# A change to a kernel

A Trainium2 kernel in raw Bass. Each change is traced through the code before it is run; then its result is given, and at the end why.

## The inputs

From the reference program:

~~~python
kernel_name = 'mk_lm_tower_d1_tok_ids4096_r4_4f096e'
~~~

The reference program's inputs, by name, type and shape:

~~~text
x: int32 [8, 512]
L0_tok_probs: float32 [8]
L0_tok_E_in: float32 [8, 50257, 32]
L0_tok_W_out: float32 [8, 1024, 32]
L0_attn_in_proj_w: float32 [1024, 4096]
L0_attn_conv_w: float32 [2048, 4]
L0_attn_conv_b: float32 [2048]
L0_attn_x_proj_w: float32 [96, 2048]
L0_attn_dt_proj_w: float32 [2048, 64]
L0_attn_dt_bias: float32 [2048]
L0_attn_A_log: float32 [2048, 16]
L0_attn_D_param: float32 [2048]
L0_attn_out_proj_w: float32 [1024, 2048]
L0_attn_dt_ln_w: float32 [64]
L0_attn_B_ln_w: float32 [16]
L0_attn_C_ln_w: float32 [16]
L0_ffn_W: float32 [1024, 1024]
L0_ffn_b: float32 [1024]
L0_ffn_A: float32 [64, 1024]
L0_ffn_B: float32 [1024, 64]
L0_ffn_gate_w: float32 [4, 1024]
L0_ffn_gate_b: float32 [4]
~~~

## The kernel

This version passes the check below. Parts that the changes do not touch are left out, as marked.

~~~python
from contextlib import ExitStack
import concourse.bass as bass
from concourse import mybir
ALU = mybir.AluOpType
ACT = mybir.ActivationFunctionType
AX = mybir.AxisListType
F32 = mybir.dt.float32
I32 = mybir.dt.int32
P = 128
TB = 4
GT = 4
HB = 2
# ... lines 13 to 15 left out
STEPS = 64
SLOTS = 4 * STEPS
# ... lines 18 to 27 left out
X_SLOT = {4 * (25 + c) + 3: c for c in range(16)}
XP_SLOT = {4 * (29 + 2 * q) + m: (q, m) for q in range(8) for m in range(4)}
BCT_SLOT = 4 * 47 + 3
Z_SLOT = {36: 4, 37: 5, 74: 6, 75: 7, 78: 8, 79: 9, 83: 10, 84: 11, 198: 12, 199: 13, 202: 14, 203: 15,
# ... lines 32 to 40 stand in the diff
A_RS = {4 * (h + 21) + 2: tp for tp, h in HALVES}
A_FL = {4 * (h + 23) + 2: tp for tp, h in HALVES}
# ... lines 43 to 50 stand in the diff
V_S = {4 * h + (42, 80)[half]: (tp, half) for tp, h in HALVES for half in range(2)}
V_M = {4 * (h + 20) + 1: tp for tp, h in HALVES}
V_SC = {4 * (h + 23) + 3: tp for tp, h in HALVES}
V_CH = {4 * (h + 24) + 3: tp for tp, h in HALVES}
V_ADD = {4 * h + (109, 126)[half]: (tp, half) for tp, h in HALVES for half in range(2)}
V_CONV = A_TAP
V_SUM = {slot + 7: gi for slot, gi in D_SLOT.items()}
V_E2, V_NORM, A_NORM, V_SCALE = 16, 4 * 45, 4 * 45 + 2, 4 * 47
P_E2, P_NORM = V_E2 + 5, A_NORM + 4
P_RS = {slot + 4: tp for slot, tp in A_RS.items()}
# ... lines 61 to 68 left out
def by_vector(S, tb):
    return tb < TB - 1 or S % 16 == 15
def ge(eng, sem, value):
    if value <= 0:
        return
    eng.wait_ge(sem, value)
class It:
    def __init__(self, b, nb):
        self.b = b
        self.nb = nb
        self.scan = 0 <= b < nb
        self.behind = 1 <= b <= nb
# ... lines 81 to 90 stand in the diff
            rows += [(slot, bank, (kind, b + 1)) for kind, slot in (("E1", E1_SLOT), ("E3", E3_SLOT)) for bank in "mx"]
            rows += [(E2_SLOT[2 * k], bank, ("E2", b + 1)) for k, bank in enumerate("mx")]
            rows += [(slot, "m", ("X", b + 1, c)) for slot, c in X_SLOT.items()]
            rows += [(min(XP_SLOT), "x", ("XP", b + 1)), (BCT_SLOT, "m", ("B", b + 1))]
# ... lines 95 to 106 stand in the diff
def orders(nb):
# ... lines 108 to 116 stand in the diff
            place[kind, batch, tile] = len(place)
    emptied, dt_before, last = {"m": {}, "x": {}}, {"m": {}, "x": {}}, {"m": None, "x": None}
    count = {"m": 0, "x": 0}
    for banks, key in rows:
        for bank in banks:
            emptied[bank][key] = count[bank]
            if last[bank] is not None and last[bank][0] == "D":
                dt_before[bank][key] = GT * last[bank][1] + last[bank][2] + 1
            last[bank] = key
            if key[0] != "D":
                count[bank] += 1
# ... lines 128 to 131 left out
def build(nc, ids, ein, wout, probs_col, w_in, conv_w, conv_b, wx, dtw, dt_bias, a_log, d_par, ln_w,
          w_o, w_f, ag, bt, gate_b, out):
    NB, L, H = out.shape
    DT = conv_w.shape[1]
    KH = H // P
    R = dtw.shape[0]
    N = a_log.shape[2]
    E = wx.shape[2]
    LR = bt.shape[0] - 1
    NR = ag.shape[2] - LR
    LC = LR + NR
    LH = L // 2
    RANK = 2 * P
    GROUPS = DT // GT
# ... lines 146 to 153 left out
    m_fill, x_fill, m_after_dt, x_after_dt, ring = orders(NB)
    by_place = {place: key for key, place in ring.items()}
    with ExitStack() as ctx:
# ... lines 157 to 160 left out
        def sem(name):
            return ctx.enter_context(nc.semaphore(name))
# ... lines 163 to 190 left out
        cz = sb("cz", [P, 2, 2, L])
        z_st = sb("z_st", [P, 2, 2, L])
# ... lines 193 to 197 left out
        ident = sb("ident", [P, P])
        ones_sb = sb("ones_sb", [P, P])
        zero_sb = sp_tmp[:, 0, 0:P]
        cw_sb = sb("cw_sb", [P, DT, 4])
        cb_sb = sb("cb_sb", [P, DT])
        dtb_sb = sb("dtb_sb", [P, DT])
# ... lines 204 to 229 left out
        hT_ps = psum("hT_ps", [P, 2, L])
        f_ps = psum("f_ps", [P, HB, L])
        m_ps = psum("m_ps", [P, L])
        x_ps = psum("x_ps", [P, L])
        x_bank = (dA_ps[:, 0, :], dA_ps[:, 1, :], hT_ps[:, 0, :], hT_ps[:, 1, :])
        w_loaded = [sem(f"w_loaded{j}") for j in range(4)]
        y_loaded = [sem(f"y_loaded{j}") for j in range(4)]
        m_loaded = [sem(f"m_loaded{j}") for j in range(4)]
        m_stored = [sem(f"m_stored{j}") for j in range(4)]
        chunk_loaded = [sem(f"chunk_loaded{j}") for j in range(3)]
# ... lines 240 to 245 stand in the diff
        xcg_loaded, szg_loaded, dtw_loaded, idx_loaded, lowb_loaded, wf_loaded, bt_loaded = (
            sem(n) for n in ("xcg_loaded", "szg_loaded", "dtw_loaded", "idx_loaded", "lowb_loaded", "wf_loaded", "bt_loaded"))
        low_stored, out_stored, b_stored, bias_stored, consts, consts_w = (
            sem(n) for n in ("low_stored", "out_stored", "b_stored", "bias_stored", "consts", "consts_w"))
        hT_ready, back_mm, dt_mm, o_step, emb_mm, f_step, l3_mm, fl_mm, rt_mm, f_mm, e1_mm, e2_mm, e3_mm, x_mm, z_mm, xp_mm, bct_mm = (
            sem(n) for n in ("hT_ready", "back_mm", "dt_mm", "o_step", "emb_mm", "f_step", "l3_mm", "fl_mm", "rt_mm", "f_mm",
                             "e1_mm", "e2_mm", "e3_mm", "x_mm", "z_mm", "xp_mm", "bct_mm"))
        wt_mm, g_mm, chunk_mm, sums_mm, ag_mm, ag_done, bias_mm, bias_copied = (
            sem(n) for n in ("wt_mm", "g_mm", "chunk_mm", "sums_mm", "ag_mm", "ag_done", "bias_mm", "bias_copied"))
        m_free, x_free, f_free, p_free = sem("m_free"), sem("x_free"), sem("f_free"), sem("p_free")
        scan_done, stt_done, part_scaled, part_added, gate_done, routed, shifted, bc_done, c_copied, dt_done = (
            sem(n) for n in ("scan_done", "stt_done", "part_scaled", "part_added", "gate_done", "routed", "shifted", "bc_done",
                             "c_copied", "dt_done"))
        var1_done, mv2_done, rms_done, rstd1_done, rstd2_done, rrms_done, root_chain, rrms_chain, rstd1_near, rstd2_near, rrms_near, newton = (
            sem(n) for n in ("var1_done", "mv2_done", "rms_done", "rstd1_done", "rstd2_done", "rrms_done", "root_chain", "rrms_chain", "rstd1_near", "rstd2_near",
                             "rrms_near", "newton"))
        dev_done = sem("dev_done")
        e_chain, l_chain, conv_chain, sh_chain, rt_chain, bc_chain = (
            sem(n) for n in ("e_chain", "l_chain", "conv_chain", "sh_chain", "rt_chain", "bc_chain"))
        setup_v, setup_a, setup_p, wp_chain, wpc_ready, g_ready = (
            sem(n) for n in ("setup_v", "setup_a", "setup_p", "wp_chain", "wpc_ready", "g_ready"))
        exp_done, low_scaled, tap_done, silu_done, zsilu_done, sp_chain, sp_done, exp_scores, sums_copied, wt_evac, st_evac = (
            sem(n) for n in ("exp_done", "low_scaled", "tap_done", "silu_done", "zsilu_done", "sp_chain", "sp_done",
                             "exp_scores", "sums_copied", "wt_evac", "st_evac"))
        mul_done, dtu_done, yg_done = (sem(n) for n in ("mul_done", "dtu_done", "yg_done"))
# ... lines 271 to 276 stand in the diff
                    step(It(b, NB), s)
        @block.sync
        def _(sp):
            def load_w(bb, pos, src):
                j, prev = pos % 4, pos - 4
                if prev < 0 and bb == 0:
                    sp.wait_ge(sums_mm, 2)
                elif prev % 24 < 16:
                    ge(sp, o_step, 32 * bb + 16 * (prev // 24) + prev % 24 + 1)
                else:
                    ge(sp, f_step, 16 * bb + 8 * (prev // 24) + prev % 24 - 16 + 1)
                sp.dma_start(w_ring[:, j, :], src).then_inc(w_loaded[j], 16)
# ... lines 289 to 295 left out
            def load_m(kind, batch, tile):
                place = ring[kind, batch, tile]
                j = place % 4
                if place >= 4:
                    kind_before, batch_before, tile_before = by_place[place - 4]
                    sp.wait_ge(x_mm if kind_before == "X" else z_mm, 16 * batch_before + tile_before + 1)
                if batch == 0 and tile % 4 == 0:
                    for part in (2 * (tile // 4), 2 * (tile // 4) + 1):
                        part += 0 if kind == "X" else 8
                        sp.wait_ge(m_stored[part % 4], 16 * (part // 4 + 1))
                sp.dma_start(m_ring[:, j, :], m_dram[tile if kind == "X" else 16 + tile]).then_inc(m_loaded[j], 16)
            def load_chunk(c, after):
                ge(sp, chunk_mm, after)
                sp.dma_start(chunks[chunk_at[c]][:, :, :], w_in[4 * c:4 * c + 4].rearrange("e p d -> p e d")) \
                    .then_inc(chunk_loaded[chunk_at[c]], 16)
            def load_dtw(gn):
                ge(sp, dt_mm, 4 * gn)
                gi = gn % GROUPS
                sp.dma_start(dtw_sb[0:R, :], dtw[:, gi * L:(gi + 1) * L]).then_inc(dtw_loaded, 16)
# ... lines 315 to 322 stand in the diff
            def load_szg(b, g, pair):
                sp.wait_ge(z_stored[pair], 16 * (4 * b + g + 1))
                sp.dma_start(szg[:, :, :], sz_dram[b:b + 1, 4 * g + 2 * pair:4 * g + 2 * pair + 2, :, :]
                              .rearrange("o i p t -> p (o i) t")).then_inc(szg_loaded, 16)
            def load_idx(bn):
                for tb in range(TB):
                    ge(sp, low_loaded[tb], 16 * bn)
# ... lines 330 to 335 stand in the diff
                        if kp >= 0:
                            load_w(bb, 24 * tp + 8 * half + kp, w_o[8 * half + kp])
                            load_y(bb, tp, half, kp)
                        elif half == 0:
                            ge(sp, emb_mm, 4 * bb + 2 * tp)
                            sp.wait_ge(low_stored, 16 * (bb + 1))
                            sp.dma_start(lowTb[:, :, :, :].rearrange("p b k t -> p (b k t)"),
                                         low_dram[bb, :, tp * L:(tp + 1) * L]).then_inc(lowb_loaded, 16)
                    if it.behind and slot in W_SLOT and W_SLOT[slot][3] == 0:
                        tp, half, k, m = W_SLOT[slot]
# ... lines 346 to 353 stand in the diff
                        half = SUMS_SLOT[slot][0]
                        if half:
                            sp.wait_ge(sums_mm, 1)
                        else:
                            sp.wait_ge(chunk_mm, 16)
                        sp.dma_start(w_ring[:, :, :], w_f[4 * half:4 * half + 4].rearrange("k p c -> p k c")).then_inc(wf_loaded, 16)
# ... lines 360 to 378 left out
                if n == 2 and (it.scan if g else it.scan_before):
                    gp, by = (g - 1) % GROUPS, it.b if g else it.b - 1
                    sp.wait_ge(yg_done, 4 * (G - 1) + 2)
                    sp.nop(nofuse=True)
                    load_szg(by, gp, 1)
            for dst, src in ((wout_sb, wout), (pc_sb, probs_col)):
                sp.dma_start(dst[:], src).then_inc(consts_w, 16)
            load_idx(0)
            for c in range(3):
                load_chunk(c, 0)
            for dst, src in ((a_sb[:], a_log), (cw_sb[:], conv_w), (cb_sb[:], conv_b), (dtb_sb[:], dt_bias), (d_sb[:], d_par),
                             (lnw_sb[:, 0:R], ln_w[:, 0:R]), (lnw_sb[:, R + 1:E + 1], ln_w[:, R:E]), (gb_sb[:], gate_b),
                             (wx_sb[:], wx), (ag_sb[:], ag), (bt_sb[0:LR, :], bt[0:LR, :])):
                sp.dma_start(dst, src).then_inc(consts, 16)
            load_idx(1)
            load_chunk(3, 2)
# ... lines 395 to 408 stand in the diff
            nc.gpsimd.memset(zero_sb, 0.0).then_inc(setup_p, 1)
            pool.wait_ge(setup_p, 1)
            nc.gpsimd.affine_select(out=ident[:, :], in_=zero_sb, compare_op=ALU.not_equal, fill=1.0, base=0,
# ... lines 412 to 459 left out
            def second_root(bb, tp):
                at = 2 * bb + tp
                pool.wait_ge(rstd2_near, at + 1)
# ... lines 463 to 465 left out
                pool.wait_ge(rstd2_done, at + 1)
# ... lines 467 to 518 left out
        def _(pe):
            def weights_turned():
# ... lines 521 to 523 left out
                for q, bank in enumerate(banks):
                    for hk in (2 * q, 2 * q + 1):
                        for k in range(2):
                            mm = nc.tensor.transpose(bank[:, ((hk % 2) * 2 + k) * P:((hk % 2) * 2 + k + 1) * P],
                                                     wpc[:, k, hk * P:(hk + 1) * P], ident[:, :])
                    mm.then_inc(wt_mm, 1)
            def gram():
                pe.wait_ge(wt_evac, 4)
                for k in range(2):
                    for hk in range(KH):
                        mm = nc.tensor.matmul(m_ps[:, k * RANK:(k + 1) * RANK], wpcT[:, hk, k * P:(k + 1) * P], wpcT[:, hk, :],
# ... lines 535 to 541 left out
            def x_empty(key):
                if key in x_after_dt:
                    pe.wait_ge(dt_done, x_after_dt[key])
                else:
                    ge(pe, x_free, x_fill[key])
            def dense_sums(half, m):
# ... lines 548 to 551 left out
                mm = nc.tensor.matmul(f_ps[:, half, :], ones_sb[:, :], w_ring[:, m // 2, (m % 2) * L:(m % 2 + 1) * L],
# ... lines 553 to 555 left out
            def score_sums():
                pe.wait_ge(sums_copied, 1)
                for k in range(KH):
                    mm = nc.tensor.matmul(f_ps[:, 0, 0:LC], ones_sb[:, :], ag_sb[:, k, :], start=(k == 0), stop=(k == KH - 1))
                mm.then_inc(ag_mm, 1)
            def fold_rows(c, k, hk):
# ... lines 562 to 565 left out
                mm = nc.tensor.matmul(f_ps[:, k, :].rearrange("p (e d) -> p e d", e=4), wpcT[:, hk, k * P:(k + 1) * P],
# ... lines 567 to 569 left out
            def states_transposed(it, s, tb):
# ... lines 571 to 581 left out
                for i in range(GT):
                    mm = nc.tensor.transpose(hT_ps[:, tb % 2, i * P:(i + 1) * P],
                                             h_sb[:, s % 2, i, tb * P:(tb + 1) * P], ident[:, :])
                mm.then_inc(hT_ready, 1)
            def y_back(it, s, half):
                G = GROUPS * it.b + s // 16
                for i in (2 * half, 2 * half + 1):
# ... lines 589 to 592 left out
                    for tb in range(TB):
                        mm = nc.tensor.transpose(hT_ps[:, i % 2, tb * P:(tb + 1) * P], y_acc[:, tb, i * P:(i + 1) * P],
                                                 ident[:, :])
                    mm.then_inc(back_mm, 1)
            def dt_raw(gn, g, i):
# ... lines 598 to 603 left out
                bank = x_ps if dt_in_x(g, i) else m_ps
                nc.tensor.matmul(bank[:, :], dtw_sb[:, i * P:(i + 1) * P], dtB[0:R + 1, :], start=True, stop=True) \
                    .then_inc(dt_mm, 1)
            def out_rows(bb, tp, half, kp, m):
                i, tb = m // 2, m % 2
                if kp < 0:
# ... lines 610 to 616 left out
                    mm = nc.tensor.matmul(f_ps[:, tb, :], lowTb[:, tb, i, :], wout_sb[:, i, half * L:(half + 1) * L],
# ... lines 618 to 627 left out
                mm = nc.tensor.matmul(f_ps[:, tb, :], y_ring[:, j, i, tb * P:(tb + 1) * P],
# ... lines 629 to 631 left out
            def rows_turned(bb, tp, j):
                tb = j // 2
                pe.wait_ge(f_free, f_fill(bb, tp, F_T + max(j - 1, 0)))
                for k in range(4):
                    hk = 4 * (j % 2) + k
                    mm = nc.tensor.transpose(f_ps[:, j % 2, k * P:(k + 1) * P], res[:, tb, hk * P:(hk + 1) * P], ident[:, :])
                mm.then_inc(l3_mm, 1)
            def rank_scores(bb, tp, m):
# ... lines 640 to 643 left out
                for k in range(4 * (m % 2), 4 * (m % 2) + 4):
                    mm = nc.tensor.matmul(x_ps[:, tb * LC:(tb + 1) * LC], h2nT[:, k, tb * P:(tb + 1) * P],
# ... lines 646 to 648 left out
            def dense_rows(bb, tp, half, k, m):
# ... lines 650 to 656 left out
                mm = nc.tensor.matmul(f_ps[:, tb, :], h2nT[:, 2 * k + i, tb * P:(tb + 1) * P],
                                      w_ring[:, j, i * L:(i + 1) * L], start=(k == 0 and i == 0), stop=False)
                if m == 3:
                    mm.then_inc(f_step, 1)
            def mask_turned(bb, tp):
# ... lines 662 to 664 left out
                for tb in range(HB):
                    mm = nc.tensor.transpose(m_ps[0:LR + 2, tb * P:(tb + 1) * P], xm[:, tb, :], ident[:, :])
                mm.then_inc(rt_mm, 1)
            def low_rank_rows(bb, tp, half):
                if half == 0:
                    pe.wait_ge(m_free, m_fill["T", bb, tp] + 1)
                    if bb == 0 and tp == 0:
                        pe.wait_ge(bt_loaded, 16)
                for tb in range(HB):
                    mm = nc.tensor.matmul(f_ps[:, tb, :], xmT[:, tb * P:(tb + 1) * P], bt_sb[:, half * L:(half + 1) * L],
                                          start=False, stop=True)
                mm.then_inc(f_mm, 1)
            def low_turned(ba, kind, ready):
                m_empty((kind, ba))
                x_empty((kind, ba))
                for tb in range(TB):
                    bank = m_ps if tb < 2 else x_ps
                    for k in range(2):
                        mm = nc.tensor.transpose(bank[:, ((tb % 2) * 2 + k) * P:((tb % 2) * 2 + k + 1) * P],
                                                 low[:, tb, k * P:(k + 1) * P], ident[:, :])
                mm.then_inc(ready, 1)
# ... lines 686 to 689 left out
            def low_normed(ba):
                pe.wait_ge(low_scaled, ba + 1)
                low_turned(ba, "E3", e3_mm)
            def low_gram(ba, tb):
# ... lines 694 to 696 left out
                bank = m_ps if tb < 2 else x_ps
                for k in range(2):
                    mm = nc.tensor.matmul(bank[:, (tb % 2) * RANK:(tb % 2 + 1) * RANK], lowT[:, ba % 2, tb, k, :], g_sb[:, k, :],
                                          start=(k == 0), stop=(k == 1))
                if tb == TB - 1:
                    mm.then_inc(e2_mm, 1)
            def in_rows(kind, batch, tile, bank, done):
                place = ring[kind, batch, tile]
                j = place % 4
                pe.wait_ge(m_loaded[j], 16 * (place // 4 + 1))
                for k in range(2):
                    mm = nc.tensor.matmul(bank, m_ring[:, j, k * P:(k + 1) * P], lowT[:, batch % 2, :, k, :],
                                          start=(k == 0), stop=(k == 1))
                mm.then_inc(done, 1)
# ... lines 711 to 713 left out
            def z_rows(bz, tile):
                if tile % 2:
                    x_empty(("Z", bz, tile))
                    in_rows("Z", bz, tile, x_ps[:, :], z_mm)
                else:
                    m_empty(("Z", bz, tile))
                    in_rows("Z", bz, tile, m_ps[:, :], z_mm)
            def xp_rows(ba, q, tb):
                if tb == 0:
                    pe.wait_ge(silu_done, 8 * ba + q + 1)
# ... lines 724 to 730 stand in the diff
                    mm.then_inc(xp_mm, 1)
            def bc_turned(ba):
                pe.wait_ge(bc_done, ba + 1)
                m_empty(("B", ba))
                for k in range(TB):
                    mm = nc.tensor.transpose(m_ps[0:R + 1 + N, k * P:(k + 1) * P], bcn[:, k, 0:R + 1 + N], ident[:, :])
                mm.then_inc(bct_mm, 1)
            def fill(it, slot):
# ... lines 739 to 759 left out
                if it.ahead:
# ... lines 761 to 764 left out
                    if slot == E3_SLOT:
                        low_normed(ba)
                    if slot in XP_SLOT:
                        xp_rows(ba, *XP_SLOT[slot])
                    if slot in X_SLOT:
# ... lines 770 to 777 stand in the diff
                        dt_raw(GROUPS * it.b + g + 1, g, i)
            def step(it, s):
                back = s % 16 == 0 and (it.scan if s else it.scan_before)
# ... lines 781 to 784 left out
                for tb in range(TB):
                    if it.scan:
                        states_transposed(it, s, tb)
                    if not back:
                        fill(it, 4 * s + tb)
                    elif tb in (1, 2):
                        fill(it, 4 * s + tb + 1)
# ... lines 792 to 797 stand in the diff
            fold(0, 1)
            pe.wait_ge(g_ready, 1)
            low_plain(0)
            fold(1, 0)
            for tb in range(TB):
# ... lines 803 to 835 stand in the diff
            def linked(chain, at, ins):
                ins.then_inc(chain, 1)
                dve.wait_ge(chain, at)
            def accumulate(S, tb):
                n = S % 16
                dve.wait_ge(hT_ready, 4 * S + tb + 1)
                if n == 0:
                    nc.vector.tensor_scalar(y_acc[:, tb, :], hT_ps[:, tb % 2, :], c_now[:, tb, n:n + 1], None, ALU.mult) \
# ... lines 844 to 852 left out
            def gate(it, s, i):
# ... lines 854 to 858 left out
                nc.vector.scalar_tensor_tensor(out=xcg[:, i, :], in0=xcg[:, i, :], scalar=d_sb[:, 4 * gp + i:4 * gp + i + 1],
                                               in1=hT_ps[:, i % 2, :], op0=ALU.mult, op1=ALU.add).then_inc(gate_done, 1)
            def softplus_sum(gn, g, i):
                bank = x_ps if dt_in_x(g, i) else m_ps
# ... lines 863 to 886 left out
            def add_rows(bb, tp, half):
                dve.wait_ge(f_mm, 4 * bb + 2 * tp + half + 1)
                for tb in range(HB):
                    ins = nc.vector.scalar_tensor_tensor(out=res[:, tb, half * L:(half + 1) * L], in0=f_ps[:, tb, :],
                                                         scalar=rstd2[:, tb:tb + 1], in1=res[:, tb, half * L:(half + 1) * L],
                                                         op0=ALU.mult, op1=ALU.add)
# ... lines 893 to 899 stand in the diff
                        out=row[:, j:L], in0=bank[:, 0:L - j], scalar=cw_sb[:, c, 3 - j:4 - j], in1=row[:, j:L],
                        op0=ALU.mult, op1=ALU.add))
                nc.vector.scalar_tensor_tensor(out=row[:, 3:L], in0=bank[:, 0:L - 3], scalar=cw_sb[:, c, 0:1], in1=row[:, 3:L],
                                               op0=ALU.mult, op1=ALU.add).then_inc(done, 1)
            def scores(bb, tp):
                base = 3 * (2 * bb + tp)
                dve.wait_ge(x_free, x_fill["FL", bb, tp] + 1)
# ... lines 907 to 915 left out
            def choose(bb, tp):
# ... lines 917 to 919 left out
                at = [base]
# ... lines 921 to 941 left out
            def project_squares(ba):
                x = x_ps[:, 0:TB * E].rearrange("p (b c) -> p b c", b=TB)
                dve.wait_ge(xp_mm, 8 * ba + 8)
                ge(dve, c_copied, ba)
                nc.vector.tensor_copy(bcn[:, :, 0:R], x[:, :, 0:R]).then_inc(bc_chain, 1)
                nc.vector.tensor_copy(bcn[:, :, R + 1:E + 1], x[:, :, R:E]).then_inc(x_free, 1)
                dve.wait_ge(bc_chain, 3 * ba + 1)
                dve.wait_ge(x_free, x_fill["XP", ba] + 1)
# ... lines 950 to 1023 left out
            dve.wait_ge(consts, 16 * NCONST)
# ... lines 1025 to 1034 left out
        def _(act):
# ... lines 1036 to 1044 left out
            def fold_stored(c, k):
                at = 2 * c + k
                j = at % 4
                act.wait_ge(chunk_mm, at + 1)
                ge(act, m_stored[j], 16 * (at // 4))
                nc.scalar.activation(folded[:, j, :], f_ps[:, k, :], ACT.Copy).then_inc(st_evac, 1)
                act.wait_ge(st_evac, at + 1)
                act.dma_start(m_dram[4 * c:4 * c + 4, :, k * P:(k + 1) * P].rearrange("e p d -> p e d"),
                              folded[:, j, :].rearrange("p (e d) -> p e d", e=4)).then_inc(m_stored[j], 16)
            def softplus_parts(gn, g, i):
                bank, tmp, base = x_ps if dt_in_x(g, i) else m_ps, sp_tmp[:, i % 2, :], 2 * (4 * gn + i)
                act.wait_ge(dt_mm, 4 * gn + i + 1)
                ge(act, dt_done, 4 * gn + i - 1)
                nc.scalar.activation(tmp, bank[:, :], ACT.Abs).then_inc(sp_chain, 1)
                act.wait_ge(sp_chain, base + 1)
                nc.scalar.activation(tmp, tmp, ACT.Exp, scale=-1.0).then_inc(sp_chain, 1)
                act.wait_ge(sp_chain, base + 2)
                nc.scalar.activation(tmp, tmp, ACT.Ln, bias=1.0).then_inc(sp_done, 1)
# ... lines 1063 to 1073 left out
                ge(act, mul_done, 4 * (S - 3))
                act.dma_start(b_row[:, j, :], b_dram[b:b + 1, 0, n * L:(n + 1) * L].to_broadcast([P, L])) \
                    .then_inc(b_loaded[j], 16)
# ... lines 1077 to 1098 stand in the diff
            def z_silu(bz, q):
                act.wait_ge(m_free, m_fill["Z", bz, 2 * q] + 1)
                act.wait_ge(x_free, x_fill["Z", bz, 2 * q + 1] + 1)
                nc.scalar.activation(z_st[:, q % 2, :, :], z_st[:, q % 2, :, :], ACT.Silu).then_inc(zsilu_done, 1)
                nc.scalar.preload_act_table_set(EXP_LN_SET)
                act.wait_ge(zsilu_done, 8 * bz + q + 1)
                act.dma_start(sz_dram[bz:bz + 1, 2 * q:2 * q + 2, :, :].rearrange("o i p t -> p (o i) t"),
                              z_st[:, q % 2, :, :]).then_inc(z_stored[q % 2], 16)
            def scale_part(S):
                tb, b, n = TB - 1, S // STEPS, S % 16
# ... lines 1109 to 1114 left out
                nc.scalar.activation(y_acc[:, tb, :] if n == 0 else y_part[:, :], hT_ps[:, tb % 2, :], ACT.Copy,
                                     scale=c_now[:, tb, n:n + 1]).then_inc(part_scaled, 1)
            def low_copied(ba, half):
                if half == 0:
                    act.wait_ge(e1_mm, ba + 1)
                    ge(act, z_mm, 16 * (ba - 1))
                    nc.scalar.activation(lowT[:, ba % 2, 0:2, :, :], m_ps[:, :].rearrange("p (b k t) -> p b k t", b=2, k=2),
                                         ACT.Copy).then_inc(m_free, 1)
                    return
                nc.scalar.activation(lowT[:, ba % 2, 2:4, :, :], x_ps[:, :].rearrange("p (b k t) -> p b k t", b=2, k=2),
                                     ACT.Copy).then_inc(x_free, 1)
                act.wait_ge(m_free, m_fill["E1", ba] + 1)
                act.wait_ge(x_free, x_fill["E1", ba] + 1)
                act.dma_start(low_dram[ba], lowT[:, ba % 2, :, :, :].rearrange("p b k t -> p (b k t)")).then_inc(low_stored, 16)
            def low_roots(ba):
                act.wait_ge(m_free, m_fill["E2", ba] + 1)
                act.wait_ge(x_free, x_fill["E2", ba] + 1)
# ... lines 1132 to 1134 left out
                nc.scalar.activation(rstd1[:, :], rstd1[:, :], ACT.Exp, scale=-0.5).then_inc(rstd1_near, 1)
# ... lines 1136 to 1142 left out
            def normed_copied(ba, half):
                if half == 0:
                    act.wait_ge(e3_mm, ba + 1)
                    act.wait_ge(low_stored, 16 * (ba + 1))
                    nc.scalar.activation(lowT[:, ba % 2, 0:2, :, :], m_ps[:, :].rearrange("p (b k t) -> p b k t", b=2, k=2),
                                         ACT.Copy).then_inc(m_free, 1)
                    return
                nc.scalar.activation(lowT[:, ba % 2, 2:4, :, :], x_ps[:, :].rearrange("p (b k t) -> p b k t", b=2, k=2),
                                     ACT.Copy).then_inc(x_free, 1)
            def bc_copied(ba):
                act.wait_ge(bct_mm, ba + 1)
                ge(act, b_stored, 16 * ba)
                nc.scalar.activation(dtB[:, :], m_ps[0:R + 1 + N, :], ACT.Copy).then_inc(m_free, 1)
                act.wait_ge(m_free, m_fill["B", ba] + 1)
# ... lines 1157 to 1163 left out
            def rows_scale(bb, tp):
                at = 2 * bb + tp
# ... lines 1166 to 1172 left out
            def project_roots(ba):
                act.wait_ge(rms_done, ba + 1)
                nc.scalar.activation(rms[:, 0, :], rms_sum[:, 0, :], ACT.Ln, scale=1.0 / R, bias=eps_sb[:, 1:2])
                nc.scalar.activation(rms[:, 1:3, :], rms_sum[:, 1:3, :], ACT.Ln, scale=1.0 / N, bias=eps_sb[:, 1:2]).then_inc(rrms_chain, 1)
                act.wait_ge(rrms_chain, ba + 1)
                nc.scalar.activation(rms[:, :, :], rms[:, :, :], ACT.Exp, scale=-0.5).then_inc(rrms_near, 1)
# ... lines 1179 to 1188 left out
            def scores_copied(bb, tp):
                act.wait_ge(fl_mm, 2 * bb + tp + 1)
                ge(act, routed, 2 * bb + tp)
                nc.scalar.activation(fl_sb[:, :, :], x_ps[:, 0:HB * LC].rearrange("p (b c) -> p b c", b=HB),
                                     ACT.Copy).then_inc(x_free, 1)
            def beside(it, slot):
                bb, ba = it.b - 1, it.b + 1
                if it.behind:
# ... lines 1197 to 1207 left out
                    if slot in A_XM:
# ... lines 1209 to 1211 left out
                        nc.scalar.activation(xmT[:, :], m_ps[0:LR + 2, 0:LH], ACT.Copy).then_inc(m_free, 1)
# ... lines 1213 to 1217 left out
                if it.ahead:
# ... lines 1219 to 1228 left out
                    if slot in A_TAP:
                        tap(ba, A_TAP[slot], m_ps[:, :])
                    if slot in A_SILU:
                        q = A_SILU[slot]
                        act.wait_ge(m_free, m_fill["X", ba, 2 * q + 1] + 1)
                        conv_silu(ba, q)
                        nc.scalar.preload_act_table_set(EXP_LN_SET)
                        conv_stored(ba, q)
                    if slot == BCT_SLOT + 6:
                        bc_copied(ba)
# ... lines 1239 to 1253 stand in the diff
                        softplus_parts(GROUPS * it.b + g + 1, g, i)
                if it.b == 0 and slot - 6 in SUMS_SLOT and SUMS_SLOT[slot - 6][1] == KH - 1:
                    sums_kept(SUMS_SLOT[slot - 6][0])
            def step(it, s):
                S, g, n = STEPS * it.b + s, s // 16, s % 16
                G = GROUPS * it.b + g
                for i in range(GT):
                    if i == 1 and 0 <= S - 2 < NB * STEPS and not by_vector(S - 2, TB - 1):
                        scale_part(S - 2)
                    if it.scan:
# ... lines 1264 to 1266 left out
                        if S == 0 and i < 2:
                            act.wait_ge(p_free, 16)
                        nc.scalar.activation(dA_ps[:, i % 2, :], dt_sb[:, g % 2, i, :], ACT.Exp,
                                             scale=a_sb[:, 4 * g + i, n:n + 1]).then_inc(exp_done, 1)
                    beside(it, 4 * s + i)
                if s + 2 < STEPS:
                    if it.scan:
                        b_broadcast(it.b, s + 2)
                elif it.ahead:
                    b_broadcast(it.b + 1, s + 2 - STEPS)
                if n in (2, 4) and (it.scan if g else it.scan_before):
                    gp, p = (g - 1) % GROUPS, n // 2 - 1
                    by = it.b if g else it.b - 1
                    act.wait_ge(yg_done, 4 * (G - 1) + 2 * p + 2)
# ... lines 1281 to 1286 stand in the diff
            low_copied(0, 0)
            low_copied(0, 1)
# ... lines 1289 to 1333 stand in the diff
    import numpy as _np
    import concourse.bacc as _bacc
    from concourse import mybir as _mybir
    from concourse.bass_utils import run_bass_kernel_spmd as _run
    a = {k: _np.asarray(v) for k, v in inputs.items()}
# ... lines 1339 to 1368 left out
~~~

## The check

Each version is built for the chip and then run in the instruction-level simulator with its race detector on. The run must end, and the outputs must be finite and agree with the reference within bounds. A version can fail by a data race, a semaphore race, a deadlock, NaN or inf, wrong values, a read of memory that it has not written, or a refusal by the build. The simulator fills memory that was never written with NaN and refuses most reads of bytes that still belong to an earlier tile.

## Change 1, to the kernel above

~~~diff
--- before.py
+++ after.py
@@ -32,9 +32,11 @@
           248: 0, 249: 1, 252: 2, 253: 3}
 D_AT = ((28, 29, 33, 34), (93, 97, 101, 105), (166, 170, 174, 178), (214, 215, 218, 219))
 D_SLOT = {slot: (g, i) for g in range(4) for i, slot in enumerate(D_AT[g])}
-FOLD_SLOT = {24 * (c - 5) + m: (c, m) for c in (5, 6, 7) for m in range(16)}
-SUMS_SLOT = {72 + 16 * half + m: (half, m) for half in range(2) for m in range(8)}
-AG_SLOT = 104
+Z_FIRST = {36: 0, 37: 1, 40: 2, 41: 3, 66: 4, 67: 5}
+FOLD_AT = {4: 2, 5: 38, 6: 62, 7: 86}
+FOLD_SLOT = {at + m: (c, m) for c, at in FOLD_AT.items() for m in range(16)}
+SUMS_SLOT = {106 + 16 * half + m: (half, m) for half in range(2) for m in range(8)}
+AG_SLOT = 138
 GATHER_AT = 40
 A_O = {4 * h + (40, 78)[half]: (tp, half) for tp, h in HALVES for half in range(2)}
 A_T = {slot + 6: tpj for slot, tpj in T_SLOT.items()}
@@ -43,8 +45,8 @@
 A_EXP = {4 * (h + 24) + 1: tp for tp, h in HALVES}
 A_XM = {4 * (h + 25) + 3: tp for tp, h in HALVES}
 A_OUT = {4 * (h + 32): tp for tp, h in HALVES}
-A_Z = {(slot + 6) % SLOTS: tile for slot, tile in Z_SLOT.items()}
 A_ZS = {3: 0, 67: 1, 78: 2, 82: 3, 99: 4, 131: 5, 223: 6, 233: 7}
+A_ZS_FIRST = {48: 0, 54: 1, 78: 2, 82: 3, 99: 4, 131: 5, 223: 6, 233: 7}
 A_TAP = {4 * (27 + c) + 1: c for c in range(16)}
 A_SILU = {4 * (29 + 2 * q) + 2: q for q in range(8)}
 A_SP = {slot + 5: gi for slot, gi in D_SLOT.items()}
@@ -81,10 +83,14 @@
         self.ahead = b < nb - 1
         self.scan_before = 1 <= b <= nb
         self.ahead2 = b + 2 < nb
-    def z_batch(self, tile):
-        return self.b if tile >= 4 else self.b + 1
-    def z_here(self, tile):
-        return self.scan if tile >= 4 else self.ahead
+    def z_tiles(self):
+        own = {slot: (self.b, tile) for slot, tile in Z_SLOT.items() if tile >= 4} if self.scan else {}
+        if self.b == 0:
+            own = {slot: (b, tile) for slot, (b, tile) in own.items() if tile >= 6}
+            own.update({slot: (0, tile) for slot, tile in Z_FIRST.items()})
+        if self.ahead:
+            own.update({slot: (self.b + 1, tile) for slot, tile in Z_SLOT.items() if tile < 4})
+        return own
     def fills(self):
         b, rows = self.b, []
         if self.ahead:
@@ -95,12 +101,12 @@
         if self.behind:
             rows += [(slot, "m", ("T", b - 1, tp)) for slot, tp in RT_SLOT.items()]
             rows += [(slot, "x", ("FL", b - 1, tp)) for slot, (tp, m) in FL_SLOT.items() if m == 0]
-        rows += [(slot, "mx"[tile % 2], ("Z", self.z_batch(tile), tile)) for slot, tile in Z_SLOT.items() if self.z_here(tile)]
+        rows += [(slot, "mx"[tile % 2], ("Z", bz, tile)) for slot, (bz, tile) in self.z_tiles().items()]
         rows += [(slot, "mx"[dt_in_x(g, i)], ("D", 4 * b + g + 1, i)) for slot, (g, i) in D_SLOT.items()
                  if (self.scan if g < 3 else self.ahead)]
         return sorted(rows)
     def tiles(self):
-        rows = [(slot, "Z", self.z_batch(tile), tile) for slot, tile in Z_SLOT.items() if self.z_here(tile)]
+        rows = [(slot, "Z", bz, tile) for slot, (bz, tile) in self.z_tiles().items()]
         if self.ahead:
             rows += [(slot, "X", self.b + 1, c) for slot, c in X_SLOT.items()]
         return sorted(rows)
@@ -108,9 +114,7 @@
     rows = [("mx", (kind, 0)) for kind in ("E1", "E2", "E3")]
     rows += [("x", ("XP", 0)), ("m", ("B", 0))]
     rows += [("mx"[dt_in_x(3, i)], ("D", 0, i)) for i in range(GT)]
-    rows += [("mx"[tile % 2], ("Z", 0, tile)) for tile in range(4)]
     place = {("X", 0, c): c for c in range(16)}
-    place.update({("Z", 0, tile): 16 + tile for tile in range(4)})
     for b in range(nb + 1):
         rows += [(bank, key) for slot, bank, key in It(b, nb).fills()]
         for slot, kind, batch, tile in It(b, nb).tiles():
@@ -240,6 +244,7 @@
         y_stored = [sem(f"y_stored{j}") for j in range(2)]
         b_loaded = [sem(f"b_loaded{j}") for j in range(4)]
         u_loaded = [sem(f"u_loaded{j}") for j in range(2)]
+        first_stored = [sem(f"first_stored{j}") for j in range(4)]
         cz_stored = [sem(f"cz_stored{j}") for j in range(2)]
         z_stored = [sem(f"z_stored{j}") for j in range(2)]
         low_loaded = [sem(f"low_loaded{j}") for j in range(TB)]
@@ -271,6 +276,8 @@
         NCONST = 11
         before_first = It(-1, NB)
         block = ctx.enter_context(nc.Block())
+        def pair_at(ba, q):
+            return z_st[:, q % 2, :, :] if ba == 0 and q % 4 >= 2 else cz[:, q % 2, :, :]
         def run(step):
             for b in range(NB + 1):
                 for s in range(STEPS):
@@ -315,8 +322,11 @@
                 sp.dma_start(dtw_sb[R:R + 1, :], bias_dram[:, gi * L:(gi + 1) * L]).then_inc(dtw_loaded, 16)
             def load_u(gn, gi, bn):
                 ge(sp, mul_done, 64 * (gn - 1))
-                for j in range(2):
-                    sp.wait_ge(cz_stored[j], 16 * (4 * bn + gi + 1))
+                for q in (2 * gi, 2 * gi + 1):
+                    if bn == 0:
+                        sp.wait_ge(first_stored[q % 4], 16 * (q // 4 + 1))
+                    else:
+                        sp.wait_ge(cz_stored[q % 2], 16 * (4 * (bn - 1) + gi + 1))
                 sp.nop(nofuse=True)
                 sp.dma_start(u_sb[:, gi % 2, :, :], xc_dram[bn:bn + 1, 4 * gi:4 * gi + 4, :, :]
                               .rearrange("o i p t -> p (o i) t")).then_inc(u_loaded[gi % 2], 16)
@@ -330,6 +340,7 @@
                 sp.dma_start(idx[:, :], ids[bn]).then_inc(idx_loaded, 16)
             def step(it, s):
                 bb = it.b - 1
+                z_tiles = it.z_tiles()
                 for slot in range(4 * s, 4 * s + 4):
                     if it.behind and slot in O_SLOT and O_SLOT[slot][3] == 0:
                         tp, half, kp, m = O_SLOT[slot]
@@ -346,8 +357,8 @@
                         load_w(bb, 24 * tp + 16 + 4 * half + k, w_f[4 * half + k])
                     if it.ahead and slot in X_SLOT:
                         load_m("X", it.b + 1, X_SLOT[slot])
-                    if slot in Z_SLOT and it.z_here(Z_SLOT[slot]):
-                        load_m("Z", it.z_batch(Z_SLOT[slot]), Z_SLOT[slot])
+                    if slot in z_tiles:
+                        load_m("Z", *z_tiles[slot])
                     if it.b == 0 and slot in FOLD_SLOT and FOLD_SLOT[slot][1] == 15 and FOLD_SLOT[slot][0] < 7:
                         load_chunk(FOLD_SLOT[slot][0] + 1, 2 * FOLD_SLOT[slot][0] + 2)
                     if it.b == 0 and slot in SUMS_SLOT and SUMS_SLOT[slot][1] == 0:
@@ -395,14 +406,13 @@
             for c in range(4):
                 load_m("X", 0, c)
             load_chunk(4, 6)
-            for c in range(4, 16):
+            for c in range(4, 8):
                 load_m("X", 0, c)
             sp.wait_ge(bias_stored, 16)
             load_dtw(0)
+            for c in range(8, 16):
+                load_m("X", 0, c)
             load_u(0, 0, 0)
-            for tile in range(4):
-                load_m("Z", 0, tile)
-            load_chunk(5, 10)
             run(step)
         @block.gpsimd
         def _(pool):
@@ -724,7 +734,7 @@
                     if q == 0:
                         x_empty(("XP", ba))
                 for c in (2 * q, 2 * q + 1):
-                    mm = nc.tensor.matmul(x_ps[:, tb * E:(tb + 1) * E], cz[:, q % 2, c % 2, tb * P:(tb + 1) * P],
+                    mm = nc.tensor.matmul(x_ps[:, tb * E:(tb + 1) * E], pair_at(ba, q)[:, c % 2, tb * P:(tb + 1) * P],
                                           wx_sb[:, c, :], start=(c == 0 and tb == 0), stop=(c == 15),
                                           skip_group_check=True)
                 if tb == TB - 1:
@@ -770,8 +780,9 @@
                         x_rows(ba, X_SLOT[slot])
                     if slot == BCT_SLOT:
                         bc_turned(ba)
-                if slot in Z_SLOT and it.z_here(Z_SLOT[slot]):
-                    z_rows(it.z_batch(Z_SLOT[slot]), Z_SLOT[slot])
+                z_tiles = it.z_tiles()
+                if slot in z_tiles:
+                    z_rows(*z_tiles[slot])
                 if slot in D_SLOT:
                     g, i = D_SLOT[slot]
                     if it.scan if g < 3 else it.ahead:
@@ -792,6 +803,13 @@
             def fold(c, k):
                 for hk in range(KH):
                     fold_rows(c, k, hk)
+            def x_pair(q):
+                for c in (2 * q, 2 * q + 1):
+                    ge(pe, p_free, c - 3)
+                    in_rows("X", 0, c, x_bank[c % 4], x_mm)
+            def xp_pair(q):
+                for tb in range(TB):
+                    xp_rows(0, q, tb)
             weights_turned()
             gram()
             fold(0, 0)
@@ -803,33 +821,33 @@
                 low_gram(0, tb)
             fold(1, 1)
             fold(2, 0)
+            low_normed(0)
+            pe.wait_ge(consts, 16 * NCONST)
+            x_empty(("XP", 0))
+            nc.tensor.transpose(hT_ps[0:DT, 1, 0:P], dtb_sb[:, :], ident[:, :]).then_inc(bias_mm, 1)
+            x_pair(0)
+            pe.wait_ge(bias_copied, 1)
+            x_pair(1)
             fold(2, 1)
-            low_normed(0)
+            x_pair(2)
+            xp_pair(0)
             fold(3, 0)
+            x_pair(3)
+            xp_pair(1)
             fold(3, 1)
-            pe.wait_ge(m_free, 3)
-            pe.wait_ge(x_free, x_fill["XP", 0])
-            pe.wait_ge(consts, 16 * NCONST)
-            nc.tensor.transpose(hT_ps[0:DT, 1, 0:P], dtb_sb[:, :], ident[:, :]).then_inc(bias_mm, 1)
-            for c in range(16):
-                if c == 3:
-                    pe.wait_ge(bias_copied, 1)
-                if c % 2 == 0 and c >= 4:
-                    for tb in range(TB):
-                        xp_rows(0, c // 2 - 2, tb)
-                ge(pe, p_free, c - 3)
-                in_rows("X", 0, c, x_bank[c % 4], x_mm)
-            for tb in range(TB):
-                xp_rows(0, 6, tb)
-            fold(4, 0)
-            for tb in range(TB):
-                xp_rows(0, 7, tb)
-            fold(4, 1)
+            x_pair(4)
+            xp_pair(2)
+            x_pair(5)
+            xp_pair(3)
+            x_pair(6)
+            xp_pair(4)
+            x_pair(7)
+            xp_pair(5)
+            xp_pair(6)
+            xp_pair(7)
             bc_turned(0)
             for i in range(GT):
                 dt_raw(0, 3, i)
-            for tile in range(4):
-                z_rows(0, tile)
             run(step)
         @block.vector
         def _(dve):
@@ -893,7 +911,7 @@
                 ins.then_inc(f_free, 1)
             def conv(ba, c, bank, done):
                 base = 2 * (16 * ba + c)
-                row = cz[:, (c // 2) % 2, c % 2, :]
+                row = pair_at(ba, c // 2)[:, c % 2, :]
                 dve.wait_ge(tap_done, 16 * ba + c + 1)
                 for j in (1, 2):
                     linked(conv_chain, base + j, nc.vector.scalar_tensor_tensor(
@@ -1077,22 +1095,29 @@
             def tap(ba, c, bank):
                 q = c // 2
                 act.wait_ge(x_mm, 16 * ba + c + 1)
-                if c % 2 == 0:
-                    ge(act, cz_stored[q % 2], 16 * (4 * ba + q // 2))
-                    ge(act, xp_mm, 8 * ba + q - 1)
-                nc.scalar.activation(cz[:, q % 2, c % 2, :], bank, ACT.Identity, scale=cw_sb[:, c, 3:4],
+                if c % 2 == 0 and ba:
+                    ge(act, cz_stored[q % 2], 16 * (4 * (ba - 1) + q // 2))
+                    act.wait_ge(xp_mm, 8 * ba + q - 1)
+                elif c % 2 == 0 and q >= 4:
+                    act.wait_ge(first_stored[q % 4], 16 * (q // 4))
+                    act.wait_ge(xp_mm, q - 3)
+                nc.scalar.activation(pair_at(ba, q)[:, c % 2, :], bank, ACT.Identity, scale=cw_sb[:, c, 3:4],
                                      bias=cb_sb[:, c:c + 1]).then_inc(tap_done, 1)
             def conv_silu(ba, q):
-                nc.scalar.activation(cz[:, q % 2, :, :], cz[:, q % 2, :, :], ACT.Silu).then_inc(silu_done, 1)
+                pair = pair_at(ba, q)
+                nc.scalar.activation(pair, pair, ACT.Silu).then_inc(silu_done, 1)
             def conv_stored(ba, q):
                 act.wait_ge(silu_done, 8 * ba + q + 1)
                 act.dma_start(xc_dram[ba:ba + 1, 2 * q:2 * q + 2, :, :].rearrange("o i p t -> p (o i) t"),
-                              cz[:, q % 2, :, :]).then_inc(cz_stored[q % 2], 16)
+                              pair_at(ba, q)).then_inc(cz_stored[q % 2] if ba else first_stored[q % 4], 16)
             def z_copied(bz, tile):
                 q = tile // 2
                 act.wait_ge(z_mm, 16 * bz + tile + 1)
                 if tile % 2 == 0:
                     ge(act, z_stored[q % 2], 16 * (4 * bz + q // 2))
+                    if bz == 0 and q < 2:
+                        act.wait_ge(first_stored[2 + q], 16 * 2)
+                        act.wait_ge(xp_mm, 8)
                     nc.scalar.activation(z_st[:, q % 2, 0, :], m_ps[:, :], ACT.Copy).then_inc(m_free, 1)
                 else:
                     nc.scalar.activation(z_st[:, q % 2, 1, :], x_ps[:, :], ACT.Copy).then_inc(x_free, 1)
@@ -1239,15 +1264,14 @@
                 if it.b == 0 and slot - 6 in FOLD_SLOT and FOLD_SLOT[slot - 6][1] % 8 == 7:
                     c, m = FOLD_SLOT[slot - 6]
                     fold_stored(c, m // 8)
-                if slot in A_Z:
-                    tile = A_Z[slot]
-                    bz = it.b if tile >= 4 or slot < 8 else it.b + 1
-                    if bz < NB and (bz or tile >= 4):
-                        z_copied(bz, tile)
-                if slot in A_ZS:
-                    q = A_ZS[slot]
-                    if it.scan and (it.b or q >= 2):
-                        z_silu(it.b, q)
+                z_tiles, z_late = it.z_tiles(), It(it.b - 1, NB).z_tiles()
+                if slot - 6 in z_tiles:
+                    z_copied(*z_tiles[slot - 6])
+                if slot - 6 + SLOTS in z_late:
+                    z_copied(*z_late[slot - 6 + SLOTS])
+                z_silus = A_ZS if it.b else A_ZS_FIRST
+                if slot in z_silus and it.scan:
+                    z_silu(it.b, z_silus[slot])
                 if slot in A_SP:
                     g, i = A_SP[slot]
                     if it.scan if g < 3 else it.ahead:
@@ -1281,6 +1305,13 @@
                     act.dma_start(y_dram[by:by + 1, 4 * gp + 2 * p:4 * gp + 2 * p + 2, :, :]
                                   .rearrange("o i p t -> p (o i) t"), xcg[:, 2 * p:2 * p + 2, :]) \
                         .then_inc(y_stored[p], 16)
+            def taps(q):
+                for c in (2 * q, 2 * q + 1):
+                    tap(0, c, x_bank[c % 4])
+            def silu_stored(q):
+                act.wait_ge(p_free, 2 * q + 2)
+                conv_silu(0, q)
+                conv_stored(0, q)
             weights_turned()
             fold_stored(0, 0)
             fold_stored(0, 1)
@@ -1289,45 +1320,47 @@
             act.wait_ge(setup_p, 8)
             act.wait_ge(consts, 16 * NCONST)
             nc.scalar.activation(a_sb[:], a_sb[:], ACT.Exp).then_inc(setup_a, 1)
-            for c, k in ((1, 0), (1, 1), (2, 0)):
-                fold_stored(c, k)
+            fold_stored(1, 0)
             low_roots(0)
-            fold_stored(2, 1)
             low_times(0, 0)
             low_times(0, 1)
+            fold_stored(1, 1)
+            fold_stored(2, 0)
             normed_copied(0, 0)
             normed_copied(0, 1)
-            fold_stored(3, 0)
-            fold_stored(3, 1)
             act.wait_ge(bias_mm, 1)
             nc.scalar.activation(dtB[0:DT, 0:P], hT_ps[0:DT, 1, 0:P], ACT.Copy).then_inc(bias_copied, 1)
             act.wait_ge(bias_copied, 1)
             act.dma_start(bias_dram[0, :].rearrange("(c p) -> c p", p=P), dtB[0:DT, 0:P]).then_inc(bias_stored, 16)
-            for q in range(8):
-                for c in (2 * q, 2 * q + 1):
-                    tap(0, c, x_bank[c % 4])
-                if q:
-                    act.wait_ge(p_free, 2 * q)
-                    conv_silu(0, q - 1)
-                    conv_stored(0, q - 1)
-            act.wait_ge(p_free, 16)
-            conv_silu(0, 7)
-            conv_stored(0, 7)
+            taps(0)
+            taps(1)
+            silu_stored(0)
+            fold_stored(2, 1)
+            taps(2)
+            silu_stored(1)
+            fold_stored(3, 0)
+            taps(3)
+            silu_stored(2)
+            fold_stored(3, 1)
+            taps(4)
+            silu_stored(3)
+            taps(5)
+            silu_stored(4)
+            taps(6)
+            silu_stored(5)
+            taps(7)
+            silu_stored(6)
+            silu_stored(7)
             nc.scalar.preload_act_table_set(EXP_LN_SET)
-            fold_stored(4, 0)
-            fold_stored(4, 1)
             act.wait_ge(setup_v, 1)
             project_roots(0)
             act.wait_ge(bias_stored, 16)
             bc_copied(0)
-            for i in range(GT):
-                softplus_parts(0, 3, i)
+            softplus_parts(0, 3, 0)
             b_broadcast(0, 0)
             b_broadcast(0, 1)
-            for q in range(2):
-                z_copied(0, 2 * q)
-                z_copied(0, 2 * q + 1)
-                z_silu(0, q)
+            for i in range(1, GT):
+                softplus_parts(0, 3, i)
             run(step)
             act.wait_ge(out_stored, 16 * 2 * NB)
 def kernel(**inputs):
~~~

### Trace

1. The diff, hunk by hunk.
 - Constants: `Z_FIRST` (tiles 0..5 at slots 36, 37, 40, 41, 66, 67); `FOLD_AT` puts chunk 4 at 2..17, chunk 5 at 38..53, chunk 6 at 62..77 and chunk 7 at 86..101; `SUMS_SLOT` 106.. and 122..; `AG_SLOT` 138. `A_Z` goes and `A_ZS_FIRST` is added.
 - `It`: `z_batch` and `z_here` become `z_tiles()`, used by `fills` and `tiles`.
 - `orders`: batch 0's first four Z tiles leave the prologue.
 - Semaphores: `first_stored[0..3]` is added. `pair_at` puts batch 0's q = 2, 3, 6, 7 in `z_st` and the rest in `cz`.
 - Sync: `load_u` waits are renumbered, Z loads follow `z_tiles`, and the prologue loads are reordered.
 - PE: `xp_rows` reads `pair_at`, Z rows follow `z_tiles`, and the prologue is interleaved.
 - Vector: `conv` writes through `pair_at`.
 - Act: `tap` and `z_copied` change their waits; `conv_silu` and `conv_stored` go through `pair_at`, and `conv_stored` increments `first_stored` for batch 0; `beside` has new Z dispatch; the prologue is reordered.

2. Prologue, PE against Act. PE: fold(1,1), fold(2,0), E3, bias transpose, pairs 0 and 1, fold(2,1), pair 2, xp 0, fold(3,0), pair 3, xp 1, fold(3,1), pair 4. Act: fold_stored(1,1), (2,0), E3 copies, bias copy, taps 0 and 1, silu 0, (2,1), taps 2, silu 1, (3,0), taps 3, silu 2, (3,1), taps 4.
 - Could the two wait on each other? xp 0 needs `silu_done` 1, which Act issues before (2,1). xp 1 needs 2, issued before (3,0). taps(4) needs `xp_mm` 1, and xp 0 precedes pair 4. fold(3,1) reuses the `f_ps` bank that (2,1) empties, before taps 2.
 - The orders agree on the printed lines.

3. Does dropping `pe.wait_ge(m_free, 3)` leave lowT half 0 unordered? `x_empty(("XP", 0))` waits for 3 x fills (E1, E2, E3). The third is the copy of half 1, issued on Act after the copy of half 0. The Trainium skill's PSUM page says ScalarE's queue is strict FIFO. The same file relies on this in `project_roots`, where only the second ACTIVATE increments `rrms_chain`. Closed.

4. Sync prologue. `load_chunk(4, 6)` waits for fold(2,1), which of the X tiles needs only 0..3, already loaded. Tile 4 needs parts 2 and 3, tile 8 parts 4 and 5, tile 12 parts 6 and 7, the last being (3,1), stored before taps 4. Bias is stored before taps 0. No cycle here.

5. `pair_at` reuse within batch 0. q = 4 reuses q = 0's buffer: `first_stored[0] >= 16` and `xp_mm >= 1`. q = 7 reuses q = 3's: `first_stored[3] >= 16` and `xp_mm >= 4`. Z tile 0 reuses `z_st[0]` after q = 6: `first_stored[2] >= 32` and `xp_mm >= 8`. These close.

6. `cz` from batch 0 to batch 1. tap(1, 0) now has `ge(act, cz_stored[0], 0)`, which is no wait, while the last DMA read of `cz[0]` is batch 0's q = 4 store, on `first_stored[0]` at 32. The wait for 32 stands in `load_u` for gi = 2 on sync. tap(1, 0) waits for `x_mm` 17, fed by a sync load at slot 103. If that `load_u` comes earlier in sync order, the chain is whole. The lines that place it (360 to 378) are left out, so this stays open.

7. Fold slots at a group boundary. Slots 64 and 65 fall in step 16, where `back` is true and the printed tb loop fills only 66 and 67. Lines 781 to 784 are left out and may fill the other two, so no finding rests on this.

8. `z_tiles()` by hand, with `self.ahead = b < nb - 1`.
 - b = 0: Z_FIRST gives tiles 0..5 of batch 0, then 74: (0, 6) and onwards, and, if ahead, 248, 249, 252, 253 for batch 1's tiles 0..3.
 - b = 1, middle: tiles 4 and up of batch 1, then batch 2's first four if ahead.
 - b = NB, last: `scan` is false and `ahead` is false, so it is empty.
 - b = -1: `scan` is false so own is {}. The `b == 0` branch is skipped. `ahead` is -1 < NB - 1, true for any NB of at least 1. The result is 248: (0, 0), 249: (0, 1), 252: (0, 2), 253: (0, 3).

9. Who calls it with b = -1? In `beside`: `z_tiles, z_late = it.z_tiles(), It(it.b - 1, NB).z_tiles()`. At it.b = 0 that is `It(-1, NB)`.
 - The dispatch is `if slot - 6 + SLOTS in z_late: z_copied(*z_late[slot - 6 + SLOTS])`, with SLOTS = 256.
 - Slots 0 and 1: 250 and 251, absent. Slot 2: 252, present, giving `z_copied(0, 2)`. Slot 3: 253, giving `z_copied(0, 3)`.
 - Does any guard remove batch 0 here? The removed code had `if bz < NB and (bz or tile >= 4)`, which refused batch 0's tiles below 4. The new lines have no such condition, and Z_FIRST changes only the b = 0 table. The call is made.
 - At b = 1 the late table is `It(0, NB)`'s, whose 252 and 253 are batch 1's real tiles, so only the first batch has this extra call.

10. What does the extra call wait for? `act.wait_ge(z_mm, 16 * bz + tile + 1)` is `z_mm >= 3`.
 - `z_mm` comes only from `z_rows`. The PE prologue no longer has `for tile in range(4): z_rows(0, tile)`, so z_mm is 0 on entering `run`. PE's Z rows are at slots 36, 37 and 40; the third is in step 10.
 - Act is at step 0, i = 2. Act's step issues the dA exponential for i, then `beside(it, 4 * s + i)`, so exponentials 0, 1 and 2 are issued and i = 3 is behind the wait.
 - Can PE reach step 10 without it? `states_transposed` runs at each tb before `fill`, and even step 0 transposes all four `h_sb[:, s % 2, i, ...]`, i = 0..3. State i = 3 comes from the scan of the missing exponential. PE therefore stops in step 0, before slot 36.
 - Act queues its instructions in order, so nothing behind the wait can go ahead. Act waits for PE's third Z tile, PE for the vector's scan, and the vector for Act's exponential: a closed cycle, with no timing in it.

11. Remaining places, briefly. Z tile 8 at slot 78 needs part 13, stored by Act at slot 83; that margin is tight but lies beyond the stop. Batch 0's `A_ZS_FIRST` slots 48 and 54 follow copies at slots 43 and 47.

12. Forecast: the prologue should run through, and then the scalar queue should stop at slot 2 of batch 0 on `z_mm >= 3`. That is certain on every schedule and is met in step 0, long before the open `cz` question of step 6 at slot 109. The expected first failure is a deadlock.

Verdict before the run: it deadlocks (chance of passing: 3 in 100).

### Result

The version deadlocked.

~~~text
DeadlockException: Deadlock detected!
simulate(): machine quiescent with 30 timeline(s) still parked — deadlock:
  core 0 I-10358: parked on SemWait { wait: SyncWait { sync_type: semaphore, id: 181, ant_name: Some("scan_done"), wait_mode: sem_ge_imm, wait_value: Some(4), wait_reg: None }, receive_overhead_ns: 29 }
  core 0 I-129: parked on SemWait { wait: SyncWait { sync_type: semaphore, id: 171, ant_name: Some("chunk_mm"), wait_mode: sem_ge_imm, wait_value: Some(10), wait_reg: None }, receive_overhead_ns: 0 }
  core 0 I-27161: parked on SemWait { wait: SyncWait { sync_type: semaphore, id: 216, ant_name: Some("exp_done"), wait_mode: sem_ge_imm, wait_value: Some(4), wait_reg: None }, receive_overhead_ns: 11 }
  core 0 I-2954: parked on SemWait { wait: SyncWait { sync_type: semaphore, id: 181, ant_name: Some("scan_done"), wait_mode: sem_ge_imm, wait_value: Some(4), wait_reg: None }, receive_overhead_ns: 35 }
  core 0 I-2956: parked on DeviceAcquir
~~~

## Trying a fix

Steps 8 to 10 found it: `It(-1, NB)` supplies `z_copied(0, 2)`, so `exp_done` stays below 4 and `scan_done` never reaches 4. The cut message omits the `z_mm` wait. `z_tiles()` must list no next-batch tiles outside a scanned batch; mending it there covers every caller.

~~~diff
--- before.py
+++ after.py
@@ -89,5 +89,5 @@
             own = {slot: (b, tile) for slot, (b, tile) in own.items() if tile >= 6}
             own.update({slot: (0, tile) for slot, tile in Z_FIRST.items()})
-        if self.ahead:
+        if self.scan and self.ahead:
             own.update({slot: (self.b + 1, tile) for slot, tile in Z_SLOT.items() if tile < 4})
         return own
~~~

For `b = -1` `z_tiles()` becomes empty; for every batch in `range(nb + 1)`, `ahead` already implies `scan`, so no count moves. What the stop hid is the risk: Z tile 8 at slot 78 needs the store at slot 83, which the scalar queue should reach from scan 20, and `cz` reuse rests on left-out placements of `load_u`. Folds at slots 64, 65, 128 and 129 likewise rest on left-out lines. These look likely sound. Chance of passing: 77 in 100.

The patched version passed the check.

The pass confirms that the phantom copy is gone and that the open places of steps 6, 7 and 11 hold in the simulator; it was not run on a chip. The patch cures the fault, adds no wait and gives up nothing. The forecast's "Folds at slots 64, 65, 128 and 129" is wrong: 128 and 129 are in `SUMS_SLOT`. Its forecasts for the left-out lines were guesses. No hunk ran alone.

## Why change 1 failed

A consumer may be issued only for a tile that some producer makes before, or without depending on, what stands behind the consumer's wait. Before the change `(bz or tile >= 4)` refused batch 0's first tiles in `beside`, and the prologue made and copied them itself. The extra copy and its wait are in the printed code. The waits for `exp_done` and `scan_done` that close the cycle stand in left-out lines, and the message shows both parked at 4. That nothing on Act passes the waiting instruction rests on the Trainium skill's PSUM page, which calls ScalarE's queue strict FIFO. The Trainium skill's page on hangs lists unsatisfiable waits as a cause, so a chip would hang too (not run).

The trace in hindsight. Steps 8 to 10 decided it and hold, by evaluating the tile table at b = -1 and following slot 2 to its wait. Steps 6 and 7 rested on left-out lines. The patched version differs in one condition and keeps those places, as well as step 11's load at slot 78, so its run settles them for the simulator: the `cz` reuse raised no race, and the fold slots at 64 and 65 caused no failure. On a chip they are not run.

To carry over. When a per-batch table replaces a guarded dispatch and is also looked up for the previous batch, evaluate it at batch -1 and check that every entry it yields has a producer that can run without what stands behind the consumer's wait.
